# A change to a kernel

A Trainium2 kernel in Tile for eight cores. Each change is traced through the code before it is run; then its result is given, and at the end why.

## The inputs

From the reference program:

~~~python
kernel_name = 'mk_hybrid_d1_jaxref_r4_0cd301'
~~~

The reference program's inputs, by name, type and shape, before any split over the cores:

~~~text
L0_attn_a_x: bfloat16 [8, 512, 256]
L0_attn_a_w_qkv: bfloat16 [768, 256]
L0_attn_a_w_proj: bfloat16 [256, 256]
L0_attn_b_in_proj_weight: bfloat16 [768, 256]
L0_attn_b_in_proj_bias: bfloat16 [768]
L0_attn_b_rel_pos_keys: bfloat16 [33, 256]
L0_attn_b_out_w: bfloat16 [256, 256]
L0_attn_b_out_b: bfloat16 [256]
L0_ffn_Wq: bfloat16 [256, 256]
L0_ffn_bq: bfloat16 [256]
L0_ffn_Wk: bfloat16 [256, 256]
L0_ffn_bk: bfloat16 [256]
L0_ffn_Wv: bfloat16 [256, 256]
L0_ffn_bv: bfloat16 [256]
L0_ffn_Wo: bfloat16 [256, 256]
L0_ffn_bo: bfloat16 [256]
L0_ffn_router_w: bfloat16 [256, 1]
L0_ffn_router_b: bfloat16 [1]
L0_ffn_W1: bfloat16 [4, 256, 1024]
L0_ffn_b1: bfloat16 [4, 1024]
L0_ffn_W2: bfloat16 [4, 1024, 256]
L0_ffn_b2: bfloat16 [4, 256]
L0_ffn_ln1_g: bfloat16 [256]
L0_ffn_ln1_b: bfloat16 [256]
L0_ffn_ln2_g: bfloat16 [256]
L0_ffn_ln2_b: bfloat16 [256]
~~~

## The kernel

This version passes the check below. Parts that the changes do not touch are left out, as marked.

~~~python
import heapq
import concourse.bass as bass
import concourse.tile as tile
from concourse import mybir
F32 = mybir.dt.float32
F16 = mybir.dt.float16
BF = mybir.dt.bfloat16
I32 = mybir.dt.int32
ACTF = mybir.ActivationFunctionType
ALU = mybir.AluOpType
GROUPS = [list(range(8))]
NT = 4
SEL = 128.0
def input_shard_spec():
    return {"L0_attn_a_x": (("core_a", "core_b", "hbm"), None, None)}
def heads(ap):
    return ap.rearrange("p (h d) -> p h d", d=16)
def flat(ap):
    return ap.rearrange("p a b -> p (a b)")
class Event:
    def __init__(self):
        self.time, self.waiters = None, []
class Planner:
    LAT = {"PE": 300, "ACT": 220, "DVE": 130, "POOL": 220}
    def __init__(self, slots):
        self.free = {e: 0.0 for e in self.LAT}
        self.slots = dict(slots)
        self.later, self.time = [], 0.0
        self.queue = {k: [] for k in slots}
        self.ready, self.runnable, self.n = [], [], 0
        self.tick = [0.0]
        self.now = 0.0
        self.recent = []
        self.mode = None
        self.fill = None
    def spawn(self, gen, rank, at=0.0):
        self.n += 1
        c = [rank, self.n, max(at, self.now), gen, None]
        if at > self.time:
            self.at(at, lambda: self.runnable.append(c))
        else:
            self.runnable.append(c)
    def at(self, t, do):
        self.n += 1
        heapq.heappush(self.later, (t, self.n, do))
    def acquire(self, c, slot):
        c[2] = max(c[2], self.time)
        if self.slots[slot]:
            self.slots[slot] -= 1
            self.runnable.append(c)
        else:
            self.queue[slot].append(c)
    def release(self, slot):
        q = self.queue[slot]
        self.slots[slot] += 1
        if q:
            q.sort(key=lambda w: (w[0], w[1]))
            self.acquire(q.pop(0), slot)
    def advance(self, c, sent=None):
        while True:
# ... lines 61 to 72 left out
            elif kind == "wait":
                ev = req[1]
                if ev.time is None:
                    ev.waiters.append(c)
                    return
                c[2] = max(c[2], ev.time)
            elif kind == "set":
# ... lines 80 to 84 left out
                ev.waiters = []
            elif kind == "acq":
                self.at(c[2], lambda: self.acquire(c, req[1]))
                return
            elif kind == "rel":
                self.at(c[2], lambda slot=req[1]: self.release(slot))
    def clock(self, t):
        k = int((t + PHASE) // 3413)
        while len(self.tick) <= k:
            self.tick.append(0.0)
        warm = k > 0 and self.tick[k - 1] >= 3060
        return (0.513 if k > 1 and self.tick[k - 2] >= 3060 else 0.4167) if warm else 0.8333
    def columns(self, t, work):
        cols, weight, mode = work
        clk = self.clock(t)
        if mode != self.mode:
            cols += 200
        elif mode == SCORES:
            cols /= 2
        ns = 10 + cols * clk
        self.mode = None if mode == SCORES and mode == self.mode else mode
        self.tick[int((t + PHASE) // 3413)] += weight
        self.recent.append((t + ns / 2, weight))
        return ns
    def load(self, t):
        self.recent = self.recent[-40:]
        return sum(r[1] for r in self.recent if r[0] > t - 3413)
    def engine(self, c):
        if len(c[4]) == 1:
            return next(iter(c[4]))
        return min(c[4], key=lambda e: max(self.free[e], c[2]) + c[4][e])
    def keep_warm(self, t):
        while True:
            at = max(self.free["PE"], self.fill[1])
            clk = self.clock(at)
            if self.load(min(t, at + 2000)) >= 3300 or at + FILL * clk + 60 > t:
                return
            if self.queue["mm"] or not self.slots["mm"]:
                return
            self.free["PE"] = at + self.columns(at, (FILL, FILL, (128, False)))
            self.fill[0]()
    def idle(self, slot, n):
        return self.slots[slot] >= n and not self.queue[slot]
    def first(self, cs, e):
        if e == "PE":
            lone = [c for c in cs if c[4]["PE"][2] == SCORES]
            if len(lone) == 1 and lone[0][0] >= 30 and self.free["ACT"] > self.free["PE"] + 300 and len(cs) > 1 and self.queue["s"]:
                cs = [c for c in cs if c is not lone[0]]
            return min(cs, key=lambda c: (c[0] + (STICKY if c[4]["PE"][2] != self.mode else 0), c[1]))
        return min(cs, key=lambda c: (c[0], c[1]))
    def run(self):
        while True:
            while self.runnable:
                self.runnable.sort(key=lambda c: (c[0], c[1]))
                self.advance(self.runnable.pop(0))
            if not self.ready and not self.later:
                break
            best = None
            for e in self.free:
                cs = [c for c in self.ready if self.engine(c) == e]
                if not cs:
                    continue
                t = max(self.free[e], min(c[2] for c in cs))
                c = self.first([c for c in cs if c[2] <= t], e)
                if best is None or t < best[0]:
                    best = (t, c, e)
            if self.later and (best is None or self.later[0][0] <= best[0]):
                self.time, _, do = heapq.heappop(self.later)
                do()
                continue
            t, c, e = best
            self.time = max(self.time, t)
            if e == "PE" and self.fill is not None:
                self.keep_warm(t)
            self.ready.remove(c)
# ... lines 160 to 163 left out
        left = {k: len(q) for k, q in self.queue.items() if q}
        assert not left, left
SCORES = (32, True)
STICKY = 0
FILL = 256
PHASE = 1690
def mm(n, cols, side=1, rows=128, extra=0):
    return (n * cols / side + extra, n * cols * rows / 128, (rows, side > 1))
def vec(n):
    return 70 + 1.04 * n
class Net:
    def __init__(self, tc, ins, outs):
        self.tc, self.nc = tc, tc.nc
        self.ins = {k[3:]: v[tuple(slice(None) for _ in v.shape)] for k, v in ins.items()}
        self.out = outs[0][:, :, :]
    def mm_tile(self, shape, dtype=F32):
        return self.psum.tile(shape, dtype, name="mm", tag="mm", bufs=4)
    def load(self):
        nc, c, ins = self.nc, self.const, self.ins
        xin = ins["attn_a_x"][0].rearrange("(i p) f -> i p f", p=128)
        self.x = [c.tile([128, 256], F32, name=f"x{t}") for t in range(NT)]
        self.xb = [c.tile([128, 256], BF, name=f"xb{t}") for t in range(NT)]
        self.wa_nat = c.tile([128, 6, 256], BF, name="wa_nat", tag="w_nat")
# ... lines 187 to 193 left out
        self.wpa_nat = c.tile([128, 2, 256], BF, name="wpa_nat")
        nc.sync.dma_start(out=self.wpa_nat[:], in_=ins["attn_a_w_proj"].rearrange("(i p) c -> p i c", p=128))
        self.wf_nat = {}
        for n in "qkv":
            t = c.tile([128, 2, 256], BF, name="wf" + n)
# ... lines 199 to 201 left out
        self.brow = c.tile([1, 3, 256], BF, name="brow")
        for k, src in enumerate((ib[:, 0:256], ib[:, 256:512], ins["ffn_bq"].unsqueeze(0))):
            nc.sync.dma_start(out=self.brow[:, k, :], in_=src)
        def bc(name, src, n=256):
            t = c.tile([128, n], BF, name=name)
            nc.sync.dma_start(out=t[:], in_=src.partition_broadcast(128))
            return t
        self.bvf = bc("bvf", ins["ffn_bv"])
        self.bc = bc
    def load_more(self):
        nc, c, ins, bc = self.nc, self.const, self.ins, self.bc
        self.wof = c.tile([128, 4, 256], BF, name="wof")
# ... lines 214 to 222 left out
        self.b1nat = c.tile([32, 128], BF, name="b1nat")
        nc.sync.dma_start(out=self.b1nat[:], in_=ins["ffn_b1"].rearrange("e (f p) -> (e f) p", p=128))
        self.b2row = c.tile([1, 4, 256], BF, name="b2row")
        nc.sync.dma_start(out=self.b2row[:], in_=ins["ffn_b2"].unsqueeze(0))
        self.w1 = c.tile([128, 4, 2, 1024], BF, name="w1")
        self.w2 = c.tile([128, 4, 8, 256], BF, name="w2")
# ... lines 229 to 233 left out
        self.wb_nat = c.tile([128, 6, 256], BF, name="wb_nat", tag="w_nat")
        nc.sync.dma_start(out=self.wb_nat[:], in_=ins["attn_b_in_proj_weight"].rearrange("(i p) c -> p i c", p=128))
        self.wpb_nat = c.tile([128, 2, 256], BF, name="wpb_nat")
        nc.sync.dma_start(out=self.wpb_nat[:], in_=ins["attn_b_out_w"].rearrange("(i p) c -> p i c", p=128))
        self.bvb = bc("bvb", ins["attn_b_in_proj_bias"][512:768])
        self.rel_nat = c.tile([33, 4, 32], BF, name="rel_nat")
# ... lines 240 to 243 left out
    def consts(self):
        nc, c = self.nc, self.const
        self.zrow = c.tile([128, 128], BF, name="zrow")
        nc.vector.memset(self.zrow[:], 0.0)
        self.id_bf = c.tile([128, 128], BF, name="id_bf")
        self.id_h = c.tile([128, 128], F16, name="id_h")
# ... lines 250 to 252 left out
        self.tri = c.tile([128, 128], BF, name="tri")
        nc.vector.memset(self.tri[:], 1.0)
        nc.gpsimd.affine_select(out=self.tri[:], in_=self.tri[:], pattern=[[1, 128]], compare_op=ALU.is_ge, fill=0.0, base=0, channel_multiplier=-1)
        self.ones_row = c.tile([128, 128], BF, name="ones_row")
        nc.vector.memset(self.ones_row[:], 1.0)
        self.ones_col = c.tile([128, 1], F16, name="ones_col")
        nc.vector.memset(self.ones_col[:], 1.0)
        self.eps = c.tile([128, 1], F32, name="eps")
        nc.vector.memset(self.eps[:], 1e-5)
        self.mhalf = c.tile([128, 1], F32, name="mhalf")
        nc.vector.memset(self.mhalf[:], -0.5)
        self.iota4 = c.tile([128, 4], F32, name="iota4")
        for e in range(4):
            nc.vector.memset(self.iota4[:, e:e + 1], float(e))
        self.c512 = c.tile([128, 1], F32, name="c512")
        nc.vector.memset(self.c512[:], 512e-14)
        self.wq_b, self.wk_b = [c.tile([128, 2, 16, 32], BF, name="w" + n) for n in ("q_b", "k_b")]
        self.wq_a, self.wk_a, self.wv_a, self.wv_b = [c.tile([128, 2, 256], BF, name=n) for n in ("wq_a", "wk_a", "wv_a", "wv_b")]
        self.wq_f, self.wk_f = self.wf_nat["q"], self.wf_nat["k"]
        self.wo_a, self.wo_b = [c.tile([128, 4, 256], BF, name=n) for n in ("wo_a", "wo_b")]
        self.wv_f = self.wf_nat["v"]
        self.npad = [c.tile([128, 2, 16, 32], BF, name="npad")] * 2
        self.parity = c.tile([128, 2], F32, name="parity")
        nc.vector.tensor_reduce(self.parity[:], self.id_bf[:].rearrange("p (r e d) -> p e r d", e=2, d=16), axis=mybir.AxisListType.XY, op=ALU.add)
        self.va_a, self.va_f, self.vab = [[c.tile([128, 16, 32], F16, name=f"va_{n}{t}") for t in range(NT)] for n in "afb"]
        self.bpad = self.act.tile([1, 2, 16, 32], BF, name="bpad", tag="every", bufs=2)
        self.bcol = c.tile([128, 2, 4], F32, name="bcol")
        self.bqf = c.tile([128, 2], F32, name="bqf")
        self.vs8 = c.tile([128, 4], F32, name="vs8")
        self.b1c = c.tile([128, 4, 8], BF, name="b1c")
        self.nb1 = c.tile([128, 4, 8], F32, name="nb1")
        self.b1f = c.tile([128, 4, 8], F32, name="b1f")
        self.crow = c.tile([128, 256], F16, name="crow")
        self.b1m = c.tile([128, 4, 8, 32], BF, name="b1m")
        self.pick = c.tile([128, 16, 128], F16, name="pick")
        self.rT = c.tile([128, 15], F16, name="rT")
        self.relk = c.tile([128, 8, 8, 16], F16, name="relk")
        self.sel = c.tile([128, 8, 16], F32, name="sel")
        self.bsel = [c.tile([128, 4, 128], BF, name=f"bsel{w}") for w in range(2)]
        self.selb = c.tile([128, 1], F32, name="selb")
        nc.vector.memset(self.selb[:], -0.25 * SEL * SEL)
        self.rbf = c.tile([128, 1], F32, name="rbf")
        self.quarter = c.tile([128, 1], F32, name="quarter")
        nc.vector.memset(self.quarter[:], 0.25)
        self.rowc = c.tile([128, 1], F16, name="rowc")
        self.rows = c.tile([128, 128], F16, name="rows")
        self.fine = c.tile([128, 20], F16, name="fine")
        self.count = c.tile([128, 16], F32, name="count")
        self.counts = c.tile([128, 8, 16], F32, name="counts")
        self.bad = c.tile([128, 1], I32, name="bad")
        self.chk = c.tile([128, 16], F32, name="chk")
        self.low = c.tile([128, 4], F32, name="low")
    def copy(self, e):
        return {"DVE": self.nc.vector.tensor_copy, "ACT": self.nc.scalar.copy, "POOL": self.nc.gpsimd.tensor_copy}[e]
    def zeros(self, tiles, value, ns, ev):
        for t in tiles:
            yield ("op", "POOL", ns)
            self.nc.gpsimd.memset(t, value)
        if ev is not None:
            yield ("set", ev)
    def transposed(self, nat, i0, evac, ns):
        yield ("acq", "mm")
        yield ("op", "PE", mm(4, 128))
        ps = self.mm_tile([128, 2, 256], BF)
        for a in range(2):
            for i in range(2):
                self.nc.tensor.transpose(ps[:, a, i * 128:(i + 1) * 128], nat[:, i0 + i, a * 128:(a + 1) * 128], self.id_bf[:])
        e = yield ("op", ns)
        evac(self.copy(e), ps)
        yield ("rel", "mm")
    def padded_qk(self, nat, i0, w):
        def evac(copy, ps):
            for a in range(2):
                copy(w[:, a, :, 0:16], heads(ps[:, a]))
        yield from self.transposed(nat, i0, evac, {"DVE": 670, "ACT": 560})
    def plain(self, nat, i0, w):
        yield from self.transposed(nat, i0, lambda copy, ps: copy(w[:], ps[:]), {"DVE": 600, "ACT": 520})
    def padded_out_proj(self, nat, npad, wo, bias):
        nc = self.nc
        yield ("op", "DVE", 280)
        for a in range(2):
            nc.vector.tensor_copy(npad[:, a, :, 0:16], heads(nat[:, a]))
        yield ("acq", "mm")
        yield ("op", "PE", mm(8, 128))
        ps = self.mm_tile([128, 4, 256], BF)
# ... lines 338 to 342 left out
        yield ("rel", "mm")
        if bias is not None:
            nc.sync.dma_start(out=wo[16:17, 0, :], in_=bias)
    def prep_a(self, which):
        i0, w = {"q": (0, self.wq_a), "k": (2, self.wk_a), "v": (4, self.wv_a)}[which]
        yield from self.plain(self.wa_nat, i0, w)
        yield ("set", self.ev["w" + which + "_a"])
    def prep_ffn(self):
# ... lines 351 to 356 left out
        nc.vector.tensor_copy(self.bpad[:, :, :, 0:16], self.brow[:, 0:2].rearrange("p w (h d) -> p w h d", d=16))
        yield ("acq", "mm")
        yield ("op", "PE", mm(10, 24))
        ps = self.mm_tile([128, 10])
# ... lines 361 to 370 left out
    def prep_moe(self):
        nc = self.nc
        yield ("acq", "mm")
        yield ("op", "PE", mm(1, 128))
        ps = self.mm_tile([128, 32], BF)
# ... lines 376 to 387 left out
        yield ("rel", "mm")
        yield ("acq", "mm")
        yield ("op", "PE", mm(36, 256, 4))
        ps = self.mm_tile([128, 256])
# ... lines 392 to 405 left out
    def prep_b(self):
# ... lines 407 to 412 left out
        yield from self.padded_out_proj(self.wpb_nat, self.npad[1], self.wo_b, self.ob_row_src)
        yield ("acq", "mm")
        yield ("op", "PE", mm(1, 128))
        ps = self.mm_tile([128, 34], BF)
# ... lines 417 to 432 left out
    def stats(self, src, bufs=None):
        nc = self.nc
        st = self.small.tile([128, 6], F32, name="st")
        mv = self.small.tile([128, 2], F32, name="mv")
        ve = self.small.tile([128, 1], F32, name="ve")
        r = self.small.tile([128, 1], F32, name="rstd") if bufs is None else self.small.tile([128, 1], F32, name="rstd", tag="rstd_x", bufs=bufs)
# ... lines 439 to 442 left out
        ev = Event()
        self.plan.spawn(self.power(r, ve, ev), 0)
        return mv, r, ev
    def power(self, r, ve, ev):
        yield ("op", "POOL", 505)
        self.nc.gpsimd.tensor_tensor(r[:], ve[:], self.mhalf[:], ALU.pow)
        yield ("set", ev)
    def ln_plain(self, src, dst, bufs=None):
        mv, r, ev = yield from self.stats(src, bufs)
        yield ("wait", ev)
        yield ("op", "DVE", 260)
        self.nc.vector.tensor_scalar(dst, src, mv[:, 0:1], r[:], ALU.subtract, ALU.mult)
        return mv, r
    def ln_affine(self, src, tmp, g, b, dst):
        nc = self.nc
        mv, r, ev = yield from self.stats(src)
        yield ("op", "DVE", 336)
        nc.vector.scalar_tensor_tensor(tmp, src, mv[:, 0:1], g, ALU.subtract, ALU.mult)
        yield ("wait", ev)
        yield ("op", "DVE", 336)
        nc.vector.scalar_tensor_tensor(dst, tmp, r[:], b, ALU.mult, ALU.add)
    def to_feature(self, src, name):
        nc = self.nc
        yield ("acq", "mm")
        yield ("op", "PE", mm(2, 128))
        ps = self.mm_tile([128, 2, 128], F16)
        for a in range(2):
            nc.tensor.transpose(ps[:, a, :], src[:, a * 128:(a + 1) * 128], self.id_h[:])
        e = yield ("op", {"DVE": 200, "ACT": 300})
        xT = self.act.tile([128, 2, 128], F16, name=name, bufs=5)
        self.copy(e)(xT[:], ps[:])
        yield ("rel", "mm")
        return xT
    def project(self, xT, w):
        nc = self.nc
        yield ("acq", "mm")
        yield ("op", "PE", mm(4, 128))
        ps = self.mm_tile([128, 2, 128])
        for g in range(2):
            for a in range(2):
                nc.tensor.matmul(ps[:, g, :], lhsT=w[:, a, 128 * g:128 * g + 128], rhs=xT[:, a, :], start=a == 0, stop=a == 1)
        return ps
    def queries(self, xT, w, b, name, bufs):
        nc = self.nc
        ps = yield from self.project(xT, w)
        e = yield ("op", {"DVE": vec(256), "ACT": 264 if b is None else 502})
        dst = self.act.tile([128, 2, 128], F16, name=name, bufs=bufs)
        if b is None:
            self.copy(e)(dst[:], ps[:])
        elif e == "DVE":
# ... lines 493 to 498 left out
    def keys(self, xT, w, name, bufs):
        nc = self.nc
        ps = yield from self.project(xT, w)
        e = yield ("op", {"DVE": vec(512), "ACT": 716})
        dst = self.act.tile([128, 2, 2, 128], F16, name=name, bufs=bufs)
        if e == "DVE":
            nc.vector.tensor_tensor(dst[:], ps[:].unsqueeze(1).to_broadcast([128, 2, 2, 128]), self.parity[:].unsqueeze(2).unsqueeze(3).to_broadcast([128, 2, 2, 128]), ALU.mult)
        else:
            for odd in range(2):
                nc.scalar.activation(dst[:, odd], ps[:], ACTF.Identity, scale=self.parity[:, odd:odd + 1])
        yield ("rel", "mm")
        return dst
    def qk(self, xT, w, b, name, bufs):
        nc = self.nc
        yield ("acq", "mm")
        yield ("op", "PE", mm(8, 128))
        ps = self.mm_tile([128, 4, 128])
# ... lines 516 to 518 left out
        dst = self.act.tile([128, 4, 128], F16, name=name, bufs=bufs)
# ... lines 520 to 523 left out
    def vproj(self, xT, w, bv, va):
        nc = self.nc
        yield ("acq", "mm")
        yield ("op", "PE", mm(2, 256))
        ps = self.mm_tile([128, 256])
        for a in range(2):
            nc.tensor.matmul(ps[:], lhsT=xT[:, a, :], rhs=w[:, a, :], start=a == 0, stop=a == 1)
        if bv is None:
            e = yield ("op", {"DVE": 200, "ACT": 300})
            self.copy(e)(va[:, :, 0:16], heads(ps[:]))
        else:
            yield ("op", "DVE", vec(256))
            nc.vector.tensor_tensor(va[:, :, 0:16], heads(ps[:]), heads(bv[:]), ALU.add)
        yield ("rel", "mm")
        return va
    def store(self, gen, table, key, ev):
        table[key] = yield from gen
        yield ("set", ev)
    def check_col(self):
        self.nchk += 1
        return self.chk[:, self.nchk - 1:self.nchk]
    def verdict(self):
# ... lines 546 to 550 left out
        for ev in self.normed:
            yield ("wait", ev)
        yield ("op", "DVE", 400)
        nc.vector.tensor_scalar(self.chk[:], self.chk[:], -512.0, None, ALU.add)
        nc.vector.tensor_tensor(self.chk[:], self.chk[:], self.chk[:], ALU.mult)
        nc.vector.tensor_scalar(self.fine[:, 0:16], self.chk[:], 4.0, None, ALU.is_le)
        nc.vector.tensor_scalar(self.fine[:, 16:20], self.low[:], 1e9, None, ALU.is_le)
        yield ("acq", "mm")
        yield ("op", "PE", mm(1, 64))
        ps = self.mm_tile([128, 20])
        nc.tensor.matmul(ps[:], lhsT=self.rows[:], rhs=self.fine[:], start=True, stop=True)
        yield ("op", "DVE", 200)
        nc.vector.tensor_reduce(self.count[:, 0:1], ps[:], axis=mybir.AxisListType.X, op=ALU.add)
        nc.vector.tensor_copy(self.count[:, 1:16], self.count[:, 0:1].to_broadcast([128, 15]))
        yield ("rel", "mm")
        yield ("op", "POOL", 1200)
        with self.tc.collective(replica_groups=GROUPS, shared_outs=[self.counts[:]], sems=1, stream="ret") as cc:
            (recv,) = cc.sems
            inc = cc.remote_dma_broadcast_einops(self.counts[:], self.count[:], remote_sem=recv, repeat="R p f -> S p R f")
            cc.wait_inc(recv, inc, acquire=[self.counts[:]])
        yield ("delay", 1500)
        yield ("op", "DVE", 300)
        nc.vector.tensor_reduce(self.count[:, 0:1], self.counts[:, :, 0], axis=mybir.AxisListType.X, op=ALU.add)
        nc.vector.tensor_scalar(self.bad[:], self.count[:, 0:1], 639.5, None, ALU.is_lt)
    def normalise(self, o, part, vs8):
        nc = self.nc
        OT = self.act.tile([128, 4, 128], F16, name="OT", bufs=3)
        ssh = self.wk.tile([128, 4, 128], F32, name="ssh")
        l = self.wk.tile([128, 4, 128], F32, name="lnS")
        if part is not None:
            yield ("op", "DVE", vec(512))
            nc.vector.tensor_tensor(part[:], part[:], o[:], ALU.add)
            o = part
            yield ("rel", "o")
            yield ("rel", "mm")
        yield ("op", "DVE", vec(512))
        nc.vector.stream_shuffle(ssh[:], o[:], [16] * 32)
        chk = self.check_col()
        done = self.normed[self.nchk - 1]
        if vs8 is None:
            yield ("op", "ACT", 520)
            nc.scalar.activation(l[:], ssh[:], ACTF.Ln)
            yield ("op", "ACT", 520)
            nc.scalar.activation(l[:], l[:], ACTF.Exp, scale=-1.0)
            yield ("op", "DVE", vec(512))
            nc.vector.tensor_tensor_reduce(flat(OT[:]), flat(o[:]), flat(l[:]), 1.0, 0.0, ALU.mult, ALU.add, accum_out=chk)
        else:
            yield ("op", "ACT", 613)
            nc.scalar.activation(l[:], ssh[:], ACTF.Ln, scale=1.0 + 512e-8, bias=self.c512[:])
            yield ("op", "DVE", 2 * vec(512))
            nc.vector.scalar_tensor_tensor(ssh[:], ssh[:], 1e-6, vs8[:].unsqueeze(2).to_broadcast([128, 4, 128]), ALU.add, ALU.mult)
            nc.vector.tensor_tensor(ssh[:], o[:], ssh[:], ALU.add)
            yield ("op", "ACT", 613)
            low = self.low[:, self.nlow:self.nlow + 1]
            self.nlow += 1
            nc.scalar.activation(l[:], l[:], ACTF.Exp, scale=-1.0, accum_out=low)
            yield ("op", "DVE", vec(512))
            nc.vector.tensor_tensor_reduce(flat(OT[:]), flat(ssh[:]), flat(l[:]), 1.0, 0.0, ALU.mult, ALU.add, accum_out=chk)
        yield ("set", done)
        if part is None:
            yield ("rel", "o")
            yield ("rel", "mm")
        return OT
    def behind(self, mm, first):
        self.tc.add_manual_dep(mm.ins, first.ins.name, mybir.DependencyInfo(mybir.DependencyClass.NoSync, mybir.DependencyReason.DATA), reason="bank order")
    def sums_tile(self):
        yield ("acq", "o")
        yield ("acq", "mm")
        yield ("op", "PE", mm(1, 60, rows=32))
        o = self.psum.tile([128, 4, 128], F32, name="o", tag="mm", bufs=4)
        self.nc.tensor.matmul(o[:, 0, 0:1], lhsT=self.zrow[0:32, :], rhs=self.zrow[0:32, 0:1], start=True, stop=False, skip_group_check=True)
        return o
    def unit(self, ps, q, kT, jp, diag, ev):
        nc = self.nc
        yield ("acq", "s")
        yield ("op", "PE", mm(8, 128, 2, 32))
        s = self.psum.tile([128, 2, 4, 128], F32, name="s", tag="s", bufs=2)
        for i in range(4):
            for h in range(2):
                sl = slice(32 * (2 * jp + h), 32 * (2 * jp + h) + 32)
                nc.tensor.matmul(s[:, h, i, :], lhsT=kT[sl, i % 2, i // 2, :], rhs=q[sl, i // 2, :], start=True, stop=True)
        yield ("op", "ACT", 910)
        p = self.pp.tile([128, 2, 4, 128], BF, name="p")
        nc.scalar.activation(p[:], s[:], ACTF.Exp, scale=0.25)
        yield ("rel", "s")
        if diag:
            yield ("op", "DVE", 600)
            pv = p[:].rearrange("p h i c -> p (h i) c")
            nc.vector.tensor_tensor(pv, pv, self.tri[:].unsqueeze(1).to_broadcast([128, 8, 128]), ALU.mult)
        ps[jp] = p
        yield ("set", ev)
    def weigh(self, o, va, ps, evs, ev, at=lambda i, j: (i % 2, j // 2, i // 2 * 2 + j % 2)):
        for e in evs:
            yield ("wait", e)
        yield ("op", "PE", mm(16, 128, 4, 128))
        for i in range(4):
            for j in range(4):
                jp, h, k = at(i, j)
                self.nc.tensor.matmul(o[32 * j:32 * j + 32, i, :], lhsT=va[:, 4 * i + j, :], rhs=ps[jp][:, h, k, :], start=False, stop=True, skip_group_check=True)
        yield ("set", ev)
    def shifted(self, o, j, i, q, kv, diag, ev, extra=None):
        nc, n = self.nc, len(kv)
        sl = slice(32 * j, 32 * j + 32)
        yield ("acq", "s")
        yield ("op", "PE", mm(n, 128))
        s = self.psum.tile([128, 2, 4, 128], F32, name="s", tag="s", bufs=2)
        seen = n if diag is None else diag + 1
        if extra is None:
            r = 2 * (i % 2) + j // 2
            rows = slice(32 * r, 32 * r + 32)
            for kt in range(seen):
                nc.tensor.matmul(s[:, 0, kt, :], lhsT=q[rows, i // 2, :], rhs=kv[kt][0][rows, j % 2, i // 2, :], start=True, stop=True)
        else:
            extra(s[:, 0, 0, :], sl, i)
        sc = self.act.tile([128, 4, 128], F32, name="part", bufs=3)
        yield ("op", "DVE", 2000)
        nc.vector.tensor_scalar(sc[:, 0:seen], s[:, 0, 0:seen], 0.25, None, ALU.mult)
        yield ("rel", "s")
        if diag is not None:
            nc.vector.tensor_scalar(sc[:, 0:seen], sc[:, 0:seen], 100.0, -100.0, ALU.min, ALU.max)
            nc.gpsimd.affine_select(out=sc[:, diag, :], in_=sc[:, diag, :], pattern=[[-1, 128]], compare_op=ALU.is_ge, fill=-100.0, base=0, channel_multiplier=1)
            if seen < n:
                nc.vector.memset(sc[:, seen:n], -100.0)
        m = self.small.tile([128, 1], F32, name="top")
        nc.vector.tensor_reduce(m[:], sc[:, 0:n], axis=mybir.AxisListType.XY, op=ALU.max)
        nc.vector.tensor_scalar(m[:], m[:], -1.0, None, ALU.mult)
        yield ("op", "ACT", 600)
        p = self.pp.tile([128, 2, 4, 128], BF, name="p")
        nc.scalar.activation(p[:, 0, 0:n], sc[:, 0:n], ACTF.Exp, bias=m[:])
        yield ("acq", "mm")
        yield ("op", "PE", mm(n, 128))
        ps = self.mm_tile([128, 4, 128], BF)
        for kt in range(n):
            nc.tensor.transpose(ps[:, kt, :], p[:, 0, kt, :], self.id_bf[:])
        yield ("op", "DVE", 400)
        pt = self.pp.tile([128, 2, 4, 128], BF, name="p")
        nc.vector.tensor_copy(pt[:, 0, 0:n], ps[:, 0:n])
        yield ("rel", "mm")
        yield ("op", "PE", mm(n, 128))
        for kt in range(n):
            nc.tensor.matmul(o[32 * j:32 * j + 32, i, :], lhsT=kv[kt][1][:, 4 * i + j, :], rhs=pt[:, 0, kt, :], start=False, stop=True, skip_group_check=True)
        yield ("set", ev)
    def attend(self, q, kv, rank, diag=None):
        o = yield from self.sums_tile()
        evs = []
        if self.shift:
            for j in range(4):
                for i in range(4):
                    ev = Event()
                    evs.append(ev)
                    yield from self.shifted(o, j, i, q, kv, diag, ev)
            return o
        for kt, (kT, va) in enumerate(kv):
            ps, pair, ev = {}, [Event(), Event()], Event()
            for jp in range(2):
                self.plan.spawn(self.unit(ps, q, kT, jp, diag == kt, pair[jp]), rank)
            self.plan.spawn(self.weigh(o, va, ps, pair, ev), rank)
            evs.append(ev)
        for ev in evs:
            yield ("wait", ev)
        return o
    def proj_tok(self, OT, wo):
        nc = self.nc
        yield ("acq", "mm")
        yield ("op", "PE", mm(4, 256))
        ps = self.mm_tile([128, 256])
        for i in range(4):
            nc.tensor.matmul(ps[:], lhsT=OT[:, i, :], rhs=wo[:, i, :], start=i == 0, stop=i == 3)
        return ps
    def a_pre(self, t):
        nc, ev = self.nc, self.ev
        xn = self.act.tile([128, 256], F16, name="xn", bufs=5)
        yield from self.ln_plain(self.xb[t][:], xn[:])
        xT = yield from self.to_feature(xn, "xT")
        yield ("wait", ev["wk_a"])
        self.plan.spawn(self.store(self.keys(xT, self.wk_a, "ka", 4), self.ka, t, ev["ka", t]), 10 + t)
        yield ("wait", ev["wq_a"])
        self.plan.spawn(self.store(self.queries(xT, self.wq_a, None, "qa", 4), self.qa, t, ev["qa", t]), 10.1 + t)
        yield ("wait", ev["wv_a"])
        self.plan.spawn(self.store(self.vproj(xT, self.wv_a, None, self.va_a[t]), self.va, t, ev["va", t]), 10.2 + t)
    def a_vsum(self):
        nc = self.nc
        for t in range(NT):
            yield ("wait", self.ev["va", t])
        yield ("wait", self.ev["ones_a"])
        yield ("acq", "mm")
        yield ("op", "PE", mm(16, 30))
        ps = self.mm_tile([128, 4])
        for i in range(4):
            for t in range(NT):
                nc.tensor.matmul(ps[:, i:i + 1], lhsT=flat(self.va_a[t][:, 4 * i:4 * i + 4, :]), rhs=self.ones_col[:], start=t == 0, stop=t == NT - 1)
        yield ("op", "DVE", 80)
        nc.vector.tensor_scalar(self.vs8[:], ps[:], 1e-8, None, ALU.mult)
        yield ("rel", "mm")
        yield ("set", self.ev["vs8"])
    def a_tile(self, t, f):
        nc, ev = self.nc, self.ev
        if t >= 1:
            yield ("wait", ev["a_att", t - 1])
        yield ("wait", ev["ones_a"])
        yield ("wait", ev["qa", t])
        n = NT if self.shift else t + 1
        for k in range(n):
            yield ("wait", ev["ka", k])
            yield ("wait", ev["va", k])
        o = yield from self.attend(self.qa[t], [(self.ka[k], self.va_a[k]) for k in range(n)], 20 + t, diag=t)
        yield ("set", ev["a_att", t])
        yield ("wait", ev["vs8"])
        OT = yield from self.normalise(o, None, self.vs8)
        yield ("wait", ev["wo_a"])
        ps = yield from self.proj_tok(OT, self.wo_a)
        yield ("op", "DVE", vec(256))
        nc.vector.tensor_tensor(self.x[t][:], self.xb[t][:], ps[:], ALU.add)
        yield ("rel", "mm")
        yield from f.pre(t)
    def a2a(self, dst, src, stream):
        with self.tc.collective(replica_groups=GROUPS, shared_outs=[dst[:]], sems=1, stream=stream) as cc:
            (recv,) = cc.sems
            inc = cc.remote_dma_broadcast_einops(dst[:], src[:], remote_sem=recv, rearrange="R (S n) f -> S (R n) f")
            cc.wait_inc(recv, inc, acquire=[dst[:]])
    def b_tile(self, g, f):
        nc, act = self.nc, self.act
        snd = act.tile([128, 256], F16, name="bsnd", bufs=4)
        yield from self.ln_plain(self.x[g][:], snd[:])
        yield ("op", "POOL", 1200)
        rcv = act.tile([128, 256], F16, name="brcv", bufs=4)
        self.a2a(rcv, snd, "fwd")
        yield ("delay", 1500)
        xT = yield from self.to_feature(rcv, "xT")
        yield ("wait", self.ev["w_b"])
        both, pair = {}, [Event(), Event()]
        for k, (w, name) in enumerate(((self.wq_b, "qb"), (self.wk_b, "kb"))):
            self.plan.spawn(self.store(self.qk(xT, w, self.bsel[k][:], name, 2), both, k, pair[k]), 1.4)
        for ev in pair:
            yield ("wait", ev)
        qT, kT = both[0], both[1]
        va = self.vab[g]
        evv = Event()
        self.plan.spawn(self.store(self.vproj(xT, self.wv_b, self.bvb, va), {}, 0, evv), 5)
        o = yield from self.sums_tile()
        evs = [Event(), Event()]
        if self.shift:
            yield ("wait", evv)
            yield from self.b_shifted(o, qT, kT, va)
            evs = []
        ps = {}
        for jp in range(len(evs)):
            self.plan.spawn(self.b_unit(ps, qT, kT, jp, evs[jp]), 6)
        if not self.shift:
            yield from self.weigh(o, va, ps, evs + [evv], Event(), lambda i, j: (j // 2, j % 2, i))
        OT = yield from self.normalise(o, None, None)
        ps = yield from self.proj_tok(OT, self.wo_b)
        csnd = act.tile([128, 256], F16, name="csnd", bufs=3)
        e = yield ("op", {"DVE": vec(256), "ACT": 300})
        self.copy(e)(csnd[:], ps[:])
        yield ("rel", "mm")
        yield ("op", "POOL", 1200)
        crcv = act.tile([128, 256], F16, name="crcv", bufs=4)
        self.a2a(crcv, csnd, "ret")
        yield ("delay", 1500)
        yield ("op", "DVE", vec(256))
        nc.vector.tensor_tensor(self.x[g][:], self.x[g][:], crcv[:], ALU.add)
        yield from f.pre(g)
    def b_shifted(self, o, qT, kT, va):
        nc = self.nc
        yield ("op", "DVE", 8000)
        qz = [self.act.tile([128, 4, 4, 128], F16, name="qz", tag="every", bufs=2) for _ in range(2)]
        for t in range(8):
            c = slice(16 * t, 16 * t + 16)
            z = qz[t // 4][:, t % 4]
            nc.vector.memset(z, 0.0)
            nc.vector.tensor_copy(z[:, :, c], qT[:, :, c])
        def scores(s, sl, i):
            nc.tensor.matmul(s, lhsT=qT[sl, i, :], rhs=kT[sl, i, :], start=True, stop=False)
            half = slice(sl.start, sl.start + 16)
            for t in range(8):
                nc.tensor.matmul(s, lhsT=qz[t // 4][half, t % 4, i, :], rhs=flat(self.relk[half, t]), start=False, stop=t == 7)
        for j in range(4):
            for i in range(4):
                yield from self.shifted(o, j, i, qT, [(kT, va)], None, Event(), scores)
    def b_unit(self, ps, qT, kT, jp, ev):
        nc = self.nc
        yield ("acq", "s")
        yield ("op", "PE", mm(16, 128, 2, 32))
        s = self.psum.tile([128, 2, 4, 128], F32, name="s", tag="s", bufs=2)
        first = []
        for h in range(2):
            sl = slice(32 * (2 * jp + h), 32 * (2 * jp + h) + 32)
            first.append(nc.tensor.matmul(s[:, h, 0, 0:1], lhsT=self.zrow[sl, :], rhs=self.zrow[sl, 0:1], start=True, stop=False, skip_group_check=True))
        for i in range(4):
            for h in range(2):
                j = 2 * jp + h
                sl = slice(32 * j, 32 * j + 32)
                self.behind(nc.tensor.matmul(s[:, h, i, :], lhsT=kT[sl, i, :], rhs=qT[sl, i, :], start=False, stop=False, skip_group_check=True), first[h])
        for t in range(8):
            for h in range(2):
                j = 2 * jp + h
                sl = slice(32 * j, 32 * j + 16)
                c = slice(16 * t, 16 * t + 16)
                nc.tensor.matmul(s[:, h, :, c], lhsT=flat(self.relk[sl, t]), rhs=qT[sl, :, c], start=False, stop=t == 7, skip_group_check=True)
        yield ("op", "ACT", 1000)
        p = self.pp.tile([128, 2, 4, 128], BF, name="p")
        nc.scalar.activation(p[:], s[:], ACTF.Exp, scale=0.25, bias=self.selb[:])
        yield ("rel", "s")
        ps[jp] = p
        yield ("set", ev)
    def out_tile(self, t, f):
        nc, tc = self.nc, self.tc
        mine = self.act.tile([128, 256], BF, name="mine", bufs=4)
        yield ("op", "DVE", 200)
        nc.vector.tensor_copy(mine[:], self.x[t][:])
        yield ("op", "POOL", 1500)
        every = self.act.tile([128, 8, 256], BF, name="every", bufs=2)
        with tc.collective(replica_groups=GROUPS, shared_outs=[every[:]], sems=1, stream="fwd") as cc:
            (recv,) = cc.sems
            inc = cc.remote_dma_broadcast_einops(every[:], mine[:], remote_sem=recv, repeat="R p f -> S p R f")
            cc.wait_inc(recv, inc, acquire=[every[:]])
        o = self.out.rearrange("r (i p) f -> i p r f", p=128)[t]
        nc.sync.dma_start(out=o[:, 0:4], in_=every[:, 0:4])
        nc.sync.dma_start(out=o[:, 4:8], in_=every[:, 4:8])
    def dummy(self):
        ps = self.mm_tile([128, FILL])
        self.nc.tensor.matmul(ps[:], lhsT=self.zrow[:, :], rhs=self.zrow[:, 0:1].to_broadcast([128, FILL]), start=True, stop=True)
    def network(self, shift):
        self.shift = shift
        plan = self.plan = Planner({"s": 2, "o": 2, "mm": 4, "h": 4, "part": 3})
        self.nchk = self.nlow = 0
        self.normed = [Event() for _ in range(16)]
        self.ka, self.qa, self.va = {}, {}, {}
        weights = ("wk_a", "wq_a", "wv_a", "wo_a", "w_f", "w_b", "moe", "ones_a", "ones_f", "zero_f", "zero_b")
        self.ev = {n: Event() for n in weights + ("vs8",)}
        for n in ("ka", "qa", "va", "a_att"):
            for t in range(NT):
                self.ev[n, t] = Event()
        f1 = Ffn(self, list(range(NT)), 0, self.va_f, ([0], [0, 1], [0, 1, 2]), (2, 1, 0, 3))
        f2 = Ffn(self, [2, 1, 0, 3], 100, self.va_a, ([0], [0, 1], [0, 1, 2]), (2, 1, 0, 3))
        for t in range(NT):
            plan.spawn(self.a_pre(t), 1 + t, at=3000 + 600 * t)
        plan.spawn(self.a_vsum(), 14)
        for t in range(NT):
            plan.spawn(self.a_tile(t, f1), 2 + t)
        f1.start(self.b_tile, f2)
        f2.start(self.out_tile, None)
        if shift:
            for n in weights:
                self.ev[n].time = 0.0
            plan.run()
            return
        plan.fill = (self.dummy, 1500)
        for n, which in enumerate("kqv"):
            plan.spawn(self.prep_a(which), 5 + n, at=3500)
        plan.spawn(self.prep_ffn(), 16, at=9000)
        plan.spawn(self.prep_moe(), 60, at=30000)
        plan.spawn(self.prep_b(), 61, at=30000)
        plan.spawn(self.verdict(), 80, at=20000)
        plan.spawn(self.zeros([t[:, :, 16:32] for t in self.va_a], 1.0, 241, self.ev["ones_a"]), 8, at=3900)
        plan.spawn(self.zeros([t[:] for t in (self.npad[0],)], 0.0, 881, self.ev["zero_f"]), 9, at=5000)
        plan.spawn(self.zeros([t[:, :, 16:32] for t in self.va_f + self.vab], 1.0, 241, self.ev["ones_f"]), 10, at=8000)
        plan.spawn(self.zeros([t[:] for t in (self.wq_b, self.wk_b)], 0.0, 881, self.ev["zero_b"]), 60, at=20000)
        E = mybir.EngineType
        with self.tc.manual_schedule(engines={E.PE, E.Activation, E.DVE, E.Pool}):
            plan.run()
    def run(self):
        self.nc.scalar.preload_act_table_set("natural_log_exp_and_others")
        self.load()
        self.consts()
        self.load_more()
        self.network(False)
        bad = self.nc.values_load(self.bad[0:1, 0:1], min_val=0, max_val=1)
        with self.tc.If(bad > 0):
            self.network(True)
class Ffn:
    def __init__(self, net, order, rank, vas, early, then):
        self.early, self.then = early, then
        self.n, self.order, self.rank, self.vas = net, order, rank, vas
        self.q, self.k, self.rstd, self.part = {}, {}, {}, {}
        self.ev = {(n, t): Event() for n in ("q", "k", "v", "part", "att") for t in range(NT)}
    def pre(self, t):
        n, nc = self.n, self.n.nc
        srch = n.act.tile([128, 256], F16, name="xn", bufs=5)
        _, self.rstd[t] = yield from n.ln_plain(n.x[t][:], srch[:], 8)
        xT = yield from n.to_feature(srch, "xT")
        yield ("wait", n.ev["w_f"])
        yield ("wait", n.ev["ones_f"])
        n.plan.spawn(n.store(n.keys(xT, n.wk_f, "kf", 8), self.k, t, self.ev["k", t]), 3)
        n.plan.spawn(n.store(n.queries(xT, n.wq_f, n.bqf, "qf", 8), self.q, t, self.ev["q", t]), 4)
        n.plan.spawn(n.store(n.vproj(xT, n.wv_f, n.bvf, self.vas[t]), {}, t, self.ev["v", t]), 5)
    def start(self, tail, nxt):
        if self.n.shift:
            for i, t in enumerate(self.order):
                self.n.plan.spawn(self.tile(i, t, self.order, self.order[i - 1] if i else None, tail, nxt), 1.5 + self.rank * 0.01)
            return
        for i in range(len(self.early)):
            self.n.plan.spawn(self.partial(i), 45 + self.rank + i)
        seq = [(self.order[i], [t for k, t in enumerate(self.order) if i >= len(self.early) or k not in self.early[i]]) for i in self.then]
        for i, (t, ks) in enumerate(seq):
            self.n.plan.spawn(self.tile(i, t, ks, seq[i - 1][0] if i else None, tail, nxt), 1.5 + self.rank * 0.01)
    def kv(self, ks):
        return [(self.k[k], self.vas[k]) for k in ks]
    def need(self, q, ks):
        yield ("wait", self.ev["q", q])
        for k in ks:
            yield ("wait", self.ev["k", k])
            yield ("wait", self.ev["v", k])
    def partial(self, i):
        n, nc = self.n, self.n.nc
        t = self.order[i]
        ks = [self.order[k] for k in self.early[i]]
        yield from self.need(t, ks)
        yield ("acq", "part")
        o = yield from n.attend(self.q[t], self.kv(ks), 45 + self.rank + i)
        e = yield ("op", {"DVE": vec(512), "ACT": 520})
        part = n.act.tile([128, 4, 128], F32, name="part", bufs=3)
        n.copy(e)(part[:], o[:])
        yield ("rel", "o")
        yield ("rel", "mm")
        self.part[t] = part
        yield ("set", self.ev["part", t])
    def tile(self, i, t, ks, before, tail, nxt):
        n, nc = self.n, self.n.nc
        yield from self.need(t, ks)
        if before is not None:
            yield ("wait", self.ev["att", before])
        o = yield from n.attend(self.q[t], self.kv(ks), 30 + i)
        yield ("set", self.ev["att", t])
        part = None
        if self.order.index(t) < len(self.early) and not n.shift:
            yield ("wait", self.ev["part", t])
            part = self.part[t]
        OT = yield from n.normalise(o, part, None)
        if part is not None:
            yield ("rel", "part")
        ps = yield from n.proj_tok(OT, n.wof)
        r1 = n.act.tile([128, 256], F32, name="r1", bufs=3)
        yield ("op", "DVE", 396)
        nc.vector.scalar_tensor_tensor(r1[:], n.x[t][:], self.rstd[t][:], ps[:], ALU.mult, ALU.add)
        yield ("rel", "mm")
        xm = n.act.tile([128, 256], F32, name="xm", bufs=4)
        yield from n.ln_affine(r1[:], xm[:], n.g1[:], n.b1n[:], xm[:])
        e = yield ("op", {"DVE": 200, "ACT": 300})
        xmh = n.act.tile([128, 256], F16, name="xn", bufs=5)
        n.copy(e)(xmh[:], xm[:])
        xmT = yield from n.to_feature(xmh, "xmT")
        evm, evx = Event(), Event()
        msk = n.small.tile([128, 4], F32, name="msk")
        n.plan.spawn(self.route(xm, msk, evm), 8)
        n.plan.spawn(self.add_bias(t, evx), 70)
        yield ("wait", n.ev["moe"])
        evs = []
        for e in range(4):
            ev = Event()
            evs.append(ev)
            n.plan.spawn(self.expert(e, xm, xmT, msk, evm, ev, 40 + i + e * 0.1), 40 + i + e * 0.1)
        for ev in evs:
            yield ("wait", ev)
        y = n.act.tile([128, 256], F32, name="y", bufs=3)
        yield ("wait", evx)
        yield from n.ln_affine(xm[:], y[:], n.g2[:], n.x[t][:], n.x[t][:])
        yield from tail(t, nxt)
    def route(self, xm, msk, evm):
        n, nc = self.n, self.n.nc
        sm = n.small
        key = sm.tile([128, 1], F32, name="key")
        junk = n.wk.tile([128, 256], F32, name="junk")
        yield ("op", "DVE", vec(256))
        nc.vector.tensor_tensor_reduce(junk[:], xm[:], n.rw[:], 1.0, 0.0, ALU.mult, ALU.add, accum_out=key[:])
        ki = sm.tile([128, 1], I32, name="ki")
        kf = sm.tile([128, 1], F32, name="kf")
        up = sm.tile([128, 1], F32, name="up")
        kq = sm.tile([128, 1], F32, name="kq")
        g = nc.gpsimd
        def floor(dst, src):
            g.tensor_copy(ki[:], src)
            g.tensor_copy(dst, ki[:])
            g.tensor_scalar(up[:], dst, src, None, ALU.is_gt)
            g.tensor_sub(dst, dst, up[:])
# ... lines 1027 to 1035 left out
    def add_bias(self, t, ev):
        n = self.n
        yield ("op", "POOL", 680)
        n.nc.gpsimd.tensor_add(n.x[t][:], n.x[t][:], n.b2n[:])
        yield ("set", ev)
    def half(self, e, fh, xmT, h, took, ev):
        n, nc = self.n, self.n.nc
        yield ("acq", "mm")
        yield ("op", "PE", mm(8, 128))
        ps = n.mm_tile([128, 4, 128])
# ... lines 1046 to 1054 left out
    def whole(self, e, xmT, h, took, ev):
        n, nc = self.n, self.n.nc
        yield ("op", "PE", mm(16, 128))
        ps = n.psum.tile([128, 8, 128], F32, name="s", tag="s", bufs=2)
# ... lines 1059 to 1068 left out
    def relu(self, e, fh, ps, h, took, ev):
        n, nc = self.n, self.n.nc
        g = yield ("op", {"DVE": vec(512), "ACT": 1004})
        if g == "DVE":
            took[0] |= 1 << fh
            nc.vector.tensor_tensor(h[:, fh * 4:fh * 4 + 4, :], ps, n.nb1[:, e, fh * 4:fh * 4 + 4].unsqueeze(2).to_broadcast([128, 4, 128]), ALU.max)
        else:
            for f4 in range(4):
                f = fh * 4 + f4
                nc.scalar.activation(h[:, f, :], ps[:, f4, :], ACTF.Relu, bias=n.b1f[:, e, f:f + 1])
        yield ("set", ev)
    def expert(self, e, xm, xmT, msk, evm, ev, rank):
        n, nc = self.n, self.n.nc
        yield ("acq", "h")
        h = n.hp.tile([128, 8, 128], F16, name="h")
        evs, took = [Event(), Event()], [0]
        if n.plan.idle("s", 2):
            yield ("acq", "s")
            n.plan.spawn(self.whole(e, xmT, h, took, evs[0]), rank)
            yield ("wait", evs[0])
# ... lines 1089 to 1091 left out
        for v in evs:
            yield ("wait", v)
        yield ("acq", "mm")
        yield ("op", "PE", mm(9, 256))
        ps = n.mm_tile([128, 256])
# ... lines 1097 to 1116 left out
        net.const, net.act, net.small, net.wk, net.pp, net.hp, net.psum = const, act, small, wk, pp, hp, psum
        net.run()
~~~

## The check

Each version is built for the chip and then run in the instruction-level simulator with its race detector on. The run must end, and the outputs must be finite and agree with the reference within bounds. A version can fail by a data race, a semaphore race, a deadlock, NaN or inf, wrong values, a read of memory that it has not written, or a refusal by the build. The simulator fills memory that was never written with NaN and refuses most reads of bytes that still belong to an earlier tile. Tile gives a tile its slot at its first write; tiles of one tag take their slots in the order in which the code first writes them, while other ready work may be reordered; a deadlock over slots is found when the kernel is built. The race detector takes semaphore waits and drains, with what follows from them, as order. Queue order serves between TensorE's matmuls and transposes, except in the row-tile case below; on another engine it does not order a compute instruction's write after an earlier compute instruction's read, whatever the distance. It also counts as data races, when nothing orders them, two engines on one PSUM bank and 32-partition quadrant, reads included; two matmuls from different row tiles of one tiling mode into one bank and quadrant; and two Pool instructions in which different Q7 cores both read or both write the same 16 partitions, the cores being counted from each operand's start partition. A wait on an engine's compute instruction covers its earlier compute instructions. Most reads of SBUF or PSUM bytes last written under another tensor's name are refused, padding included.

## Change 1, to the kernel above

~~~diff
--- before.py
+++ after.py
@@ -600,6 +600,8 @@
             yield ("op", "DVE", 2 * vec(512))
             nc.vector.scalar_tensor_tensor(ssh[:], ssh[:], 1e-6, vs8[:].unsqueeze(2).to_broadcast([128, 4, 128]), ALU.add, ALU.mult)
             nc.vector.tensor_tensor(ssh[:], o[:], ssh[:], ALU.add)
+            yield ("rel", "o")
+            yield ("rel", "mm")
             yield ("op", "ACT", 613)
             low = self.low[:, self.nlow:self.nlow + 1]
             self.nlow += 1
@@ -607,7 +609,7 @@
             yield ("op", "DVE", vec(512))
             nc.vector.tensor_tensor_reduce(flat(OT[:]), flat(ssh[:]), flat(l[:]), 1.0, 0.0, ALU.mult, ALU.add, accum_out=chk)
         yield ("set", done)
-        if part is None:
+        if part is None and vs8 is None:
             yield ("rel", "o")
             yield ("rel", "mm")
         return OT
@@ -745,8 +747,6 @@
         yield ("set", self.ev["vs8"])
     def a_tile(self, t, f):
         nc, ev = self.nc, self.ev
-        if t >= 1:
-            yield ("wait", ev["a_att", t - 1])
         yield ("wait", ev["ones_a"])
         yield ("wait", ev["qa", t])
         n = NT if self.shift else t + 1
@@ -969,8 +969,6 @@
     def tile(self, i, t, ks, before, tail, nxt):
         n, nc = self.n, self.n.nc
         yield from self.need(t, ks)
-        if before is not None:
-            yield ("wait", self.ev["att", before])
         o = yield from n.attend(self.q[t], self.kv(ks), 30 + i)
         yield ("set", self.ev["att", t])
         part = None
~~~

### Trace

1. Hunks, in order.
 - `normalise`, `vs8` branch: `rel o` and `rel mm` come straight after the last add into `ssh`.
 - `normalise`, tail: the release now also needs `vs8 is None`.
 - `a_tile`: the wait on `a_att[t-1]` is gone. It gated planner slots `o` (2) and `mm` (4).
 - `Ffn.tile`: the wait on `att[before]` is gone. It gated the same slots, in both `network(False)` and `network(True)`.

2. Is `o` read after the early release? The readers are `stream_shuffle(ssh[:], o[:]...)` and `tensor_tensor(ssh[:], o[:], ssh[:], ALU.add)`. After that `Exp` works on `l`, and the reduce takes `flat(ssh[:])`. No later read exists, and the next tile in that bank waits for the add. Only `a_tile` passes `vs8`, with `part` None, so each slot is released exactly once. This closes.

3. Can two `a_tile`s hold both `o` slots while `vs8` never comes? `a_vsum` needs one `mm` plus `va` of every tile. The two `o` holders own two `mm`, two remain, and `a_pre` needs no `o`. It closes on `yield ("set", self.ev["vs8"])`.

4. Do two `Ffn.tile`s in the main pass hold both `o` while waiting for `part`? Tiles come in the order 2, 1, 0, 3 at rank 1.5; the partials queue at 45, 46, 47. When the last key arrives, earlier holders have released, and any queued partials take `o` in rank order. With partials 0 and 1 holding, tiles 2 and 1 follow them. Tile 1 finds its part done and releases; tiles 0 and 3 follow, then partial 2. No cycle is seen. `advance` and the `wk`/`pp` buffer counts are left out, so nothing is built on those.

5. The recovery pass is built too: `with self.tc.If(bad > 0): self.network(True)` traces it whatever `bad` holds. There `start` spawns tiles 0, 1, 2, 3, all needing every key, so all become ready at once. Formerly tile 1 waited for tile 0's attention. Now tiles 0 and 1 take both `o` slots, and 2 and 3 queue.

6. Timing by the planner's numbers: each `shifted` books DVE 2000 + 400 and ACT 600, sixteen times. Two side by side book about 4.8 µs of DVE a pair, so at least 77 µs in all, and end within a few µs of each other. Tiles 2 and 3 then take both `o` for about as long again. Meanwhile tiles 0 and 1 finish their experts and reach `b_tile`'s `sums_tile`, where they queue. When tiles 2 and 3 release, `b_tile` 0 and `b_tile` 1 receive the two slots almost together.

7. What does `b_shifted` need? `qz = [... tag="every", bufs=2) for _ in range(2)]`: one call fills both slots and reads them through its sixteenth `shifted`, since `scores` loops `t` over 8 with `qz[t // 4]`. `b_tile` 0 writes its two. About 8 µs later (`("op", "DVE", 8000)`) `b_tile` 1 writes its first `qz`, the third of the tag, while many of `b_tile` 0's `shifted` calls are still unwritten in code.

8. Could Tile just run `b_tile` 0 ahead, as this pass has no `manual_schedule`? Each `shifted` writes `sc` of tag `part`, bufs 3, and first writes of one tag keep code order. `b_tile` 1's first `sc` reads scores that need its `qz`. That `qz` needs `b_tile` 0's sixteenth score set, which needs an `s` slot and, through it, earlier `sc` reads; `b_tile` 0's later `sc` come after `b_tile` 1's first `sc` in the tag. The order is circular.

9. A second cycle of the same sort: `b_tile` 2 and 3 arrive later and write `qb`/`kb` (bufs 2, both held by `b_tile` 0 and 1). Their `qk` banks stay taken until those evacuations, beside the two `o` banks. That fills the four `mm` slots, which `shifted`'s transpose of `b_tile` 0 still needs.

10. Did the earlier waits keep this apart? With `att[before]`, one slot served an FFN attention and the other a `b_tile`; the attentions ended one after another, so a following `b_tile` found both slots taken until the earlier one finished. The margin at the last pair is small but the first pair was kept apart. The change removes that stagger.

11. Weighing: releases and the main pass hold up. The recovery pass should set two `b_shifted` side by side over a two-slot tag, a slot cycle independent of data and met while building. The estimate rests on planner times with some generator lines left out. Expected: a deadlock over slots at build time.

Verdict before the run: it deadlocks (chance of passing: 20 in 100).

### Result

The version deadlocked.

~~~text
concourse.bass_interp.DeadlockException: Deadlock detected!
Tile qz_9106 (needed by I-9108, InstMemset from kernel.py::821) is waiting for a slot of tag 'every' of pool 'act' (bufs=2); all of that tag's slots are held by qz_8933, qz_8934.
Tile s_9244 (needed by I-9245, InstMatmult from kernel.py::824) is waiting for a slot of tag 's' (without tag= or offset=, a tile's tag is its name) of pool 'psum' (bufs=2); all of that tag's slots are held by s_9150, s_9198.
If the tiles on a line above must be live at the same time, raise bufs= for their tag or give some of them another tag.
Core 0, ins I-9109, InstTensorCopy from kernel.py::822 deadlocked waiting for instruction I-9108, InstMemset from kernel.py::821 to complete in instruction I-9109
Core 0, ins I-9111, InstTensorCopy from kernel.py::822 deadlocked waiting for instruction I-9110, InstMemset from kernel.py::821 to complete in instruction I-9111
Core 0, ins I-9116, InstMemset from kernel.py::821 deadlocked waiting for instruction I-9108, InstMemset from kernel.py::821 to start in instruction I-9116
Core 0, ins I-9118, InstMemset from kernel.py::821 deadlocked waiting for instruction I-9108, InstMemset from kernel.py::821 to start in instruction I-9118
Core 0, ins I-9119, InstTensorCopy from kernel.py::822 deadlocked waiting for instruction I-9108, In
~~~

## Trying a fix

Step 7 found it: qz_9106 is the next `b_shifted`'s first tile, while qz_8933 and qz_8934 fill tag `every`; s_9244 waits behind s_9150 and s_9198. Dropping `att[before]` set it off. The recovery pass needs that stagger back; the main pass does not.

~~~diff
--- before.py
+++ after.py
@@ -970,4 +970,6 @@
         n, nc = self.n, self.n.nc
         yield from self.need(t, ks)
+        if n.shift and before is not None:
+            yield ("wait", self.ev["att", before])
         o = yield from n.attend(self.q[t], self.kv(ks), 30 + i)
         yield ("set", self.ev["att", t])
~~~

With the wait back under `n.shift`, FFN attentions of the recovery pass follow one another, so `b_tile` 0 and 1 no longer receive both `o` slots together and each `b_shifted` should finish writing in code before the next fills `every`. The `a_tile` pairs stay side by side, but all FFN tiles need every key, which realigns them. The risk is the last pair's small planner margin, and a fault in the main pass that the build failure hid. Chance of passing: 82 in 100.

The patched version passed the check.

The pass confirms that the `att[before]` wait, kept only under `n.shift`, lets the recovery pass build; the patched version was not run on a chip. It gives up the overlap of FFN attentions there. "The recovery pass needs that stagger back" is too strong: a one-slot planner key held around `b_shifted` should exclude the overlap directly. The restored wait orders attentions and leaves the `b_tile`s apart only by planner order.

## Why change 1 failed

The deciding rule is that tiles of one tag take their slots in the order in which the code first writes them, and that a slot comes free only after the last use of its tile. The order of first writes comes from the check's statement; that a slot stays taken while its tile is in use shows in the message, where both slots of `every` are still held. Before the change no lock guarded the two `qz` slots; the chained FFN attentions kept one caller of `b_shifted` from starting while another was still being written in code.

On a chip. The build stops while the instructions are being ordered, so no program exists and nothing reaches a chip.

The trace in hindsight. Steps 5 and 7 decided it: the recovery pass is built too, and a second `qz` pair is asked for on a two-slot tag. Step 8 closes the circle through `sc` of tag `part`; the message names `every` and `s` instead, so that link is unconfirmed, while the `qz` half matches. Step 9's second cycle over `qb`/`kb` and `mm` does not appear in the printed message, and no run tested it alone. Steps 6 and 10 rest on planner times, with part of `advance` left out, so their microseconds stay estimates; the pass with the wait restored in the recovery pass agrees with step 10's reading of what that wait did. The pass with the early releases kept supports step 2, and steps 3 and 4 for the main pass. Step 4's order 2, 1, 0, 3 and its ranks hold for `f1` only: `f2` takes its tiles as 0, 1, 2, 3 at rank 2.5, with its partials from 145. Step 7's "the third of the tag" counts only this pass's `qz` tiles, since `bpad` and the `every` tiles of `out_tile` used the same tag before.

To carry over. When a wait that staggers generators is removed, check every path that is traced, the recovery arm included, for a routine that fills all slots of a tag and keeps them across many later first writes of shared tags.
